# A change to a kernel

A Trainium2 kernel in raw Bass. Each change is traced through the code before it is run; then its result is given, and at the end why.

## The inputs

The reference program's inputs, by name, type and shape:

~~~text
L0_attn_hidden_states: float32 [4, 256, 512]
L0_attn_Wq: float32 [4096, 512]
L0_attn_Wk: float32 [1024, 512]
L0_attn_Wv: float32 [1024, 512]
L0_attn_Wo: float32 [512, 4096]
L0_attn_Wg: float32 [4096, 512]
L0_attn_Win: float32 [32, 512]
L0_attn_dt_bias: float32 [32]
L0_attn_A_log_bias: float32 [32]
L0_attn_gnorm_w: float32 [128]
L0_ffn_router_weight: float32 [64, 512]
L0_ffn_router_bias: float32 [64]
L0_ffn_expert_bias: float32 [64, 512]
L1_attn_in_proj_w: float32 [18560, 512]
L1_attn_conv_w: float32 [10240, 1, 4]
L1_attn_conv_b: float32 [10240]
L1_attn_dt_bias: float32 [128]
L1_attn_A_log: float32 [128]
L1_attn_D: float32 [128]
L1_attn_norm_w: float32 [8192]
L1_attn_out_proj_w: float32 [512, 8192]
L1_ffn_A: float32 [64, 16, 512]
L1_ffn_B: float32 [64, 512, 16]
L1_ffn_Wr: float32 [64, 512]
~~~

## The kernel

This version passes the check below. Parts that the changes do not touch are left out, as marked.

~~~python
from contextlib import ExitStack, contextmanager
import numpy as np
import concourse.bass as bass
from concourse import mybir
F32, F32R, BF16 = mybir.dt.float32, mybir.dt.float32r, mybir.dt.bfloat16
ALU = mybir.AluOpType
ACT = mybir.ActivationFunctionType
AX = mybir.AxisListType
ds = bass.ds
P = 128
NB, SEQ, HID = 4, 256, 512
TOK = NB * SEQ
NT = TOK // P
KC = HID // P
SLAB = 512
HALF = TOK // 2
EPS = 1e-5
HEAD = 32
# ... lines 19 to 23 left out
HH1 = GH1 // 2
# ... lines 25 to 34 left out
def alone(eng):
    eng.nop(nofuse=True)
# ... lines 37 to 40 left out
def bc(ap, shape):
    return ap.unsqueeze(len(shape) - 1).broadcast_to(shape)
# ... lines 43 to 49 left out
def build(nc, d, out):
    K = Core()
    with ExitStack() as ctx:
# ... lines 53 to 57 left out
        def sb(name, shape, dt=F32):
            return ctx.enter_context(nc.sbuf_tensor(name, shape, dt))
# ... lines 60 to 63 left out
        K.SL = [sb(f"slab_lo{i}", [P, KC, SLAB], F32R) for i in range(2)]
        K.RAW = [sb(f"slab_raw{i}", [P, SLAB]) for i in range(KC)]
        K.ident = sb("ident", [P, P])
        K.st6 = sb("stats", [P, NT, 6])
        K.mv = sb("mean_var", [P, NT, 2])
        K.rstd = sb("rstd", [P, NT])
        K.mhalf = sb("minus_half", [P, NT])
        def bank(name):
            return ctx.enter_context(nc.psum_tensor(name, [P, SLAB], F32))
        K.PJ = [bank("proj0"), bank("proj1")]
        K.PT = bank("turned")
        K.PD = bank("decay")
        K.PY = bank("core_y")
        K.PO = bank("core_o")
        K.raw_loaded = [sem(f"raw_loaded{c}") for c in range(KC)]
        K.hi_done, K.lo_done = sem("hi_done"), sem("lo_done")
        K.unit_done = sem("unit_done")
        K.y_ready, K.turned = sem("y_ready"), sem("turned")
        K.ot_hi, K.ot_lo = sem("ot_hi"), sem("ot_lo")
        K.slab = K.unit = K.tile = 0
        S = {n: sem(n) for n in SEMS}
        K.S = S
        setup_phase(nc, K, d)
        sums = [nc.dram_tensor(f"sums{i}", s, F32, kind="Internal").ap() for i, s in enumerate(((NB, 2, H0 * P), (NT, P * P)))]
        bc_scratch = nc.dram_tensor("bc_scratch", (2 * G1 * N1, TOK), F32, kind="Internal").ap()
        with ExitStack() as mem:
            dt0, upto0, left0 = (mem.enter_context(nc.sbuf_tensor(n, [P, NT, H0], F32)) for n in ("dt0", "upto_sum0", "to_last0"))
            with joined(nc, K):
                norm_phase(nc, K, "a", d["w_dt0"], False)
                decay_phase(nc, K, d, 0, sums[0], dt0, [upto0, left0], d["w_kv"][0], 2 * D0)
            attention_phase(nc, K, d, sums[0], dt0, upto0, left0)
        with ExitStack() as mem:
            dt1, upto1 = (mem.enter_context(nc.sbuf_tensor(n, [P, NT, P], F32)) for n in ("dt1", "upto_sum1"))
            from_start = mem.enter_context(nc.sbuf_tensor("from_start", [P, NB, P], F32))
            to_end = mem.enter_context(nc.sbuf_tensor("to_end", [P, NB, P], F32))
            K.CW = mem.enter_context(nc.sbuf_tensor("conv_w", [P, (INTER + 2 * G1 * N1) // P, 4], F32))
            K.CB = mem.enter_context(nc.sbuf_tensor("conv_b", [P, (INTER + 2 * G1 * N1) // P], F32))
            with joined(nc, K):
                norm_phase(nc, K, "b", d["w_r0"], True)
                router_phase(nc, K, d)
                norm_phase(nc, K, "c", d["w_dt1"], True)
                decay_phase(nc, K, d, 1, sums[1], dt1, [upto1, from_start, to_end], d["w_bc"][0], SLAB)
                bc_phase(nc, K, d, bc_scratch)
            mixer_phase(nc, K, d, sums[1], bc_scratch, dt1, upto1, from_start, to_end, out)
SEMS = (
    ["loaded", "loaded2"]
    + [f"{n}_{v}" for v in "abcd" for n in ("stats", "aggr", "rs", "xn", "xnT", "xh", "xl")]
    + [f"{n}_{v}" for v in "01" for n in ("dt_ld", "dt_a", "dt_v", "dt_T", "dt_c", "dt_st")]
    + [f"{n}_{v}" for v in "01" for n in ("rt_ld", "rt_a", "rt_v", "rt_T", "rt_x")]
# ... lines 113 to 119 stand in the diff
)
def load_chunk(K, sp, n, c, src, width=SLAB):
    sp.wait_ge(K.lo_done, HEAD + KC * n + c - (KC - 1))
    sp.dma_start(K.RAW[c][:, 0:width], src).then_inc(K.raw_loaded[c], 16)
def split_hi(nc, K, act, n, par, c, last_unit, width=SLAB, scale=1.0):
    act.wait_ge(K.raw_loaded[c], HEAD + 16 * (n + 1))
    if c == 0:
        act.wait_ge(K.unit_done, HEAD + last_unit)
    if not isinstance(scale, float):
        alone(act)
    nc.scalar.activation(K.SH[par][:, c, 0:width], K.RAW[c][:, 0:width], ACT.Copy,
                         scale=scale).then_inc(K.hi_done, 1)
def split_lo(nc, K, dve, n, par, c, width=SLAB, scale=None):
    dve.wait_ge(K.hi_done, HEAD + KC * n + c + 1)
    hi = K.SH[par][:, c, 0:width].bitcast(F32)
    if scale is None:
        op = nc.vector.tensor_tensor(K.SL[par][:, c, 0:width], K.RAW[c][:, 0:width], hi, ALU.subtract)
    else:
        op = nc.vector.scalar_tensor_tensor(K.SL[par][:, c, 0:width], K.RAW[c][:, 0:width], scale, hi,
                                            ALU.mult, ALU.subtract)
    op.then_inc(K.lo_done, 1)
def unit(nc, K, pe, par, parts, wait_slab=None, wait_tile=None):
    if wait_slab is not None:
        pe.wait_ge(K.lo_done, HEAD + KC * (wait_slab + 1))
    if wait_tile is not None:
        pe.wait_ge(K.ot_lo, HEAD + wait_tile + 1)
    to = K.PJ[par] if isinstance(par, int) else par
    for c in range(KC):
        ah, al, bh, bl = parts(c)
        nc.tensor.matmul(to[:, 0:bh.shape[-1]], al, bh, start=(c == 0), stop=False)
        nc.tensor.matmul(to[:, 0:bh.shape[-1]], ah, bl, start=False, stop=False)
        mm = nc.tensor.matmul(to[:, 0:bh.shape[-1]], ah, bh, start=False, stop=(c == KC - 1))
    mm.then_inc(K.unit_done, 1)
def channel_parts(K, slot, block, half):
    def parts(c):
        a, b = slice(block * P, block * P + P), slice(half * HALF, half * HALF + HALF)
        return K.SH[slot][:, c, a], K.SL[slot][:, c, a], K.XTH[:, c, b], K.XTL[:, c, b]
    return parts
def token_parts(K, slot, t):
    def parts(c):
        a = slice(t * P, t * P + P)
        return K.XTH[:, c, a], K.XTL[:, c, a], K.SH[slot][:, c, :], K.SL[slot][:, c, :]
    return parts
def output_parts(K, slot, t):
    def parts(c):
        return K.OTH[t % 2][:, c, :], K.OTL[t % 2][:, c, :], K.SH[slot][:, c, :], K.SL[slot][:, c, :]
    return parts
def turn_tile(nc, K, pe, m, src, free, count, bank=None):
    bank = K.PT if bank is None else bank
    pe.wait_ge(K.y_ready, HEAD + m + 1)
    pe.wait_ge(free, HEAD + count)
    for r in range(KC):
        tr = nc.tensor.transpose(bank[:, r * P:(r + 1) * P], src[:, r * P:(r + 1) * P], K.ident[:, :])
# ... lines 173 to 184 left out
    S = K.S
# ... lines 186 to 210 left out
def first_loads(K, sp, n, src, width):
    for c in range(KC):
        load_chunk(K, sp, n, c, src[:, c, :], width)
# ... lines 214 to 221 left out
def norm_phase(nc, K, v, src, stats_made):
    S = K.S
# ... lines 224 to 231 left out
    def _(sp):
        first_loads(K, sp, N, src, P)
# ... lines 234 to 262 left out
    def _(pool):
        pool.wait_ge(aggr, HEAD + NT)
        alone(pool)
        nc.gpsimd.tensor_scalar(ve[:, :], K.mv[:, :, 1], EPS, None, ALU.add).then_inc(rs, 1)
        pool.wait_ge(rs, HEAD + 1)
        alone(pool)
# ... lines 269 to 290 left out
def tiles_rstd(nc, K, pool, v, k, ve):
    a, b = RSTD_OF[k]
    pool.wait_ge(K.S[f"aggr_{v}"], HEAD + b)
    alone(pool)
    nc.gpsimd.tensor_scalar(ve[:, a:b], K.mv[:, a:b, 1], EPS, None, ALU.add).then_inc(K.S[f"rs_{v}"], 1)
    pool.wait_ge(K.S[f"rs_{v}"], HEAD + 2 * k + 1)
    alone(pool)
# ... lines 298 to 318 left out
def decay_phase(nc, K, d, layer, sums, dtk, turned, first, first_width):
    S = K.S
# ... lines 321 to 324 left out
    def sb(name, shape, dt=F32):
        return mem.enter_context(nc.sbuf_tensor(f"{name}_{layer}", shape, dt))
# ... lines 327 to 332 left out
    bias, alog, ea = sb("bias", [P, 1]), sb("alog", [P, 1]), sb("ea", [P, 1])
    block = K.block
    @block.sync
    def _(sp):
        sp.dma_start(bias[:, :], d[f"dt_bias{layer}"]).then_inc(ld, 16)
# ... lines 338 to 343 left out
        if layer:
            sp.dma_start(sums.rearrange("t (h i) -> h t i", i=P), G[:, :].rearrange("h (t i) -> h t i", i=P)).then_inc(st, 16)
        else:
            for b in range(NB):
                sp.dma_start(sums[b].rearrange("c (h i) -> h c i", i=P),
# ... lines 349 to 351 left out
    def _(pe):
# ... lines 353 to 355 left out
        if layer == 0:
            for src, ready, bank in ((q, DT_READY, K.PT), (G, G_READY, K.PD), (R, R_READY, K.PO)):
                pe.wait_ge(vv, HEAD + ready)
                for i in range(2):
                    tr = nc.tensor.transpose(bank[:, i * P:(i + 1) * P], src[:, i * P:(i + 1) * P], K.ident[:, :])
                tr.then_inc(tt, 1)
        else:
            for use, (src, ready) in enumerate(((q, DT_READY), (G, G_READY))):
                pe.wait_ge(vv, HEAD + ready)
                for i, bank in enumerate((K.PT, K.PD)):
                    if use:
                        pe.wait_ge(cc, HEAD + i + 1)
                    for t in range(4):
                        at = 4 * i + t
                        tr = nc.tensor.transpose(bank[:, t * P:(t + 1) * P], src[:, at * P:(at + 1) * P], K.ident[:, :])
# ... lines 371 to 377 left out
    def _(act):
        first_hi(nc, K, act, N + 1, U, first_width)
        act.wait_ge(ld, HEAD + 32)
        nc.scalar.activation(ea[:, :], alog[:, :], ACT.Exp).then_inc(av, 1)
        for b in range(2 if layer else NB):
            half = b if layer else b // 2
            act.wait_ge(K.unit_done, HEAD + U + half + 1)
            if layer:
                nc.scalar.activation(z[:, half * HALF:(half + 1) * HALF], K.PJ[half][:, :], ACT.Identity,
                                     bias=bias[:, :]).then_inc(av, 1)
            else:
                at = slice(b * H0, (b + 1) * H0)
                nc.scalar.activation(z[at, :], K.PJ[half][at, (b % 2) * SEQ:(b % 2 + 1) * SEQ], ACT.Identity,
                                     bias=bias[at, :]).then_inc(av, 1)
        act.wait_ge(vv, HEAD + 1)
        nc.scalar.activation(e[:, :], dd[:, :], ACT.Exp).then_inc(av, 1)
# ... lines 394 to 396 left out
        nc.scalar.activation(R[:, :], dd[:, :], ACT.Exp, scale=-1.0).then_inc(av, 1)
        if layer == 0:
            for k, (dst, bank, sign) in enumerate(((dtk, K.PT, 1.0), (turned[0], K.PD, 1.0), (turned[1], K.PO, -1.0))):
                act.wait_ge(tt, HEAD + k + 1)
                nc.scalar.activation(dst[:, :, :].rearrange("p (b i) h -> p i b h", i=2),
                                     bank[:, 0:2 * P].rearrange("p (i b h) -> p i b h", i=2, b=NB), ACT.Copy, scale=sign).then_inc(cc, 1)
        else:
            upto, from_start, to_end = turned
            for i, bank in enumerate((K.PT, K.PD)):
                act.wait_ge(tt, HEAD + i + 1)
                nc.scalar.activation(dtk[:, 4 * i:4 * i + 4, :], bank[:, :].rearrange("p (t h) -> p t h", t=4), ACT.Copy).then_inc(cc, 1)
            for i, bank in enumerate((K.PT, K.PD)):
                src = bank[:, :].rearrange("p (t h) -> p t h", t=4)
                act.wait_ge(tt, HEAD + 2 + i + 1)
                nc.scalar.activation(from_start[:, 2 * i:2 * i + 2, :], src[:, 1::2, :], ACT.Exp)
                nc.scalar.activation(upto[:, 4 * i:4 * i + 4, :], src, ACT.Copy).then_inc(cc, 1)
            act.wait_ge(tt, HEAD + 5)
            nc.scalar.activation(to_end[:, :, :].rearrange("p b h -> p (b h)"), K.PT[:, :], ACT.Exp, scale=-1.0).then_inc(cc, 1)
# ... lines 415 to 454 left out
def attention_phase(nc, K, d, sums, dtk, upto, left):
    S = K.S
    N, U, T = K.slab, K.unit, K.tile
    SLOTS, OFF = 28, 12
# ... lines 459 to 461 left out
    split.update({OFF + c: [(3, c)] for c in range(4)})
    split.update({OFF + 11 + c: [(4, c)] for c in range(4)})
    ended = {1: 0, 2: 4, 3: 12, 4: OFF + 11}
    slab_of = {"k": 0, "v": 0, "q": 1, "g": 2, "o": 3}
    out_slot = {t: OFF + GATE_OUT.index(("o", t)) for t in range(NT)}
    pairs = [(b, p) for b in range(NB) for p in range(3)]
    PAIRS = len(pairs)
    with ExitStack() as mem:
        def sb(name, shape, dt=F32):
            return mem.enter_context(nc.sbuf_tensor(f"at_{name}", shape, dt))
        TB = [K.PT, K.PD]
# ... lines 473 to 480 left out
        EX = [sb(f"ex{i}", [P, REP0, P]) for i in range(2)]
# ... lines 482 to 489 left out
        GB = [sb(f"g_all{b}", [P, 2, REP0, P]) for b in range(NB)]
# ... lines 491 to 496 left out
        def load_slab(sp, n, kind, g, c):
            if kind == 0:
                load_chunk(K, sp, n, c, d["w_kv"][ds(g, 1), :, c, :].rearrange("g p n -> (g p) n"), 256)
            else:
                w = d[{1: "w_q", 2: "w_g", 3: "w_o"}[kind]]
                load_chunk(K, sp, n, c, w[ds(g, 1), :, c, :].rearrange("g p n -> (g p) n"))
        @block.sync
        def _(sp):
# ... lines 505 to 507 left out
            def round_(g, last):
# ... lines 509 to 512 left out
                for b in range(NB):
                    for it in range(2):
                        src = sums[b, it:it + 1, ds(REP0 * P * g, REP0 * P)].broadcast_to([P, REP0 * P])
                        sp.dma_start(GB[b][:, it, :, :].rearrange("p h n -> p (h n)"), src).then_inc(S["at_rows"], 16)
# ... lines 517 to 519 left out
                if not last:
# ... lines 521 to 526 left out
        def _(pe):
# ... lines 528 to 551 left out
            def round_(g):
                n, m = N + 4 * g, T + NT * g
                for s, (kind, i) in enumerate(units):
# ... lines 555 to 561 left out
                    r = s - OFF
# ... lines 563 to 594 left out
        def hi(act, n, g, j, c):
            u = U if (j == 0) else U + SLOTS * g + ended[j]
            split_hi(nc, K, act, n + j, (N + j) % 2, c, u, width=256 if j in (0, 4) else SLAB,
                     scale=gnorm[:, :] if j == 3 else 1.0)
        def lo(dve, n, j, c):
            split_lo(nc, K, dve, n + j, (N + j) % 2, c, width=256 if j in (0, 4) else SLAB,
                     scale=gnorm[:, :] if j == 3 else None)
        @block.scalar
        def _(act):
            act.wait_ge(S["at_ld"], HEAD + 48)
            def round_(g, last):
                n, u, m = N + 4 * g, U + SLOTS * g, T + NT * g
                for s, (kind, i) in enumerate(units):
                    for j, c in split.get(s, []):
                        if not (last and j == 4):
# ... lines 610 to 615 left out
                    r = s - OFF
# ... lines 617 to 625 left out
                    for k in range(PAIRS):
                        if PAIR0[k] == r:
# ... lines 628 to 631 left out
                            alone(act)
                            for h in range(REP0):
                                src, head = GB[b][:, it, h, :], ds(REP0 * g + h, 1)
                                if p == 1:
                                    ex = nc.scalar.activation(EX[k % 2][:, h, :], src, ACT.Exp, bias=left[:, jt, head])
                                else:
                                    rl = nc.scalar.activation(EX[k % 2][:, h, :], src, ACT.Relu, bias=upto[:, jt, head], scale=-1.0)
                            if p != 1:
                                rl.then_inc(S["at_rl"], 1)
                                act.wait_ge(S["at_rl"], HEAD + 8 * g + 2 * b + (p == 2) + 1)
                                ex = EX[k % 2][:, :, :].rearrange("p h n -> p (h n)")
                                ex = nc.scalar.activation(ex, ex, ACT.Exp, scale=-1.0)
# ... lines 644 to 648 left out
                    elif kind == "g":
                        act.wait_ge(K.unit_done, HEAD + u + s + 1)
                        act.wait_ge(K.turned, HEAD + m + before(i) + 1)
                        nc.scalar.activation(GT[i % GRING][:, :], K.PJ[s % 2][:, :], ACT.Tanh, scale=0.5).then_inc(S["at_th"], 1)
# ... lines 653 to 660 left out
        def _(dve):
            dve.wait_ge(S["at_ld"], HEAD + 48)
            def round_(g, last):
                n, u, m = N + 4 * g, U + SLOTS * g, T + NT * g
                for s, (kind, i) in enumerate(units):
                    for j, c in split.get(s, []):
                        if not (last and j == 4):
                            lo(dve, n, j, c)
                    r = s - OFF
# ... lines 670 to 689 left out
                    if kind == "k" or kind == "q":
# ... lines 691 to 694 left out
                        src = K.PJ[s % 2][:, :].rearrange("p (b n) -> p b n", b=2)
                        A, B = (x.rearrange("p (b n) -> p b n", b=2) for x in (ropeA[q % 3][:, :], ropeB[q % 2][:, :]))
                        h = D0 // 2
                        nc.vector.tensor_tensor(A, src, cos[:, :].unsqueeze(1).broadcast_to([P, 2, SEQ]), ALU.mult)
                        nc.vector.tensor_tensor(B[0:h], src[h:P], sin[h:P, :].unsqueeze(1).broadcast_to([h, 2, SEQ]), ALU.mult)
                        nc.vector.tensor_tensor(B[h:P], src[0:h], sin[0:h, :].unsqueeze(1).broadcast_to([h, 2, SEQ]),
# ... lines 701 to 705 left out
                    elif kind == "o":
                        dve.wait_ge(K.unit_done, HEAD + u + s + 1)
                        nc.vector.tensor_tensor(K.X[:, i, :], K.PJ[s % 2][:, :], K.X[:, i, :], ALU.add).then_inc(S["at_x"], 1)
                        if last:
# ... lines 710 to 715 left out
        def _(pool):
            def round_(g):
                m = T + NT * g
                for s, (kind, i) in enumerate(units):
                    r = s - OFF
                    if r in YSLOT:
                        t = YSLOT.index(r)
                        pool.wait_ge(S["at_ss"], HEAD + NT * g + t + 1)
                        alone(pool)
                        nc.gpsimd.tensor_scalar(rinv[t % 2][:, :], ss[t % 2][:, :], 4.0 / D0, 4 * EPS, ALU.mult, ALU.add).then_inc(S["at_p"], 1)
                        pool.wait_ge(S["at_p"], HEAD + 2 * (NT * g + t) + 1)
                        alone(pool)
# ... lines 728 to 730 left out
                        alone(pool)
                        gt = GT[t % GRING][:, :].rearrange("p (h n) -> p h n", h=REP0)
                        nc.gpsimd.tensor_tensor(gt, gt, bc(rinv[t % 2][:, :], [P, REP0, D0]), ALU.mult).then_inc(K.y_ready, 1)
                    for k in range(PAIRS):
                        if PAIR0[k] == r and pairs[k][1] != 1:
                            pool.wait_ge(S["at_m"], HEAD + PAIRS * g + k + 1)
                            alone(pool)
# ... lines 738 to 740 left out
                    for t in range(NT):
                        if YSLOT[t] - 2 == r:
                            pool.wait_ge(S["at_v"], HEAD + 2 * g + t // 4 + 1)
                            pool.wait_ge(S["at_y"], HEAD + (NT * g + (t - 2 if t % 2 == 0 else t - 3)))
                            alone(pool)
                            nc.gpsimd.tensor_tensor(XC[t % 4][:, :, :], V[:, t:t + 1, :].broadcast_to([P, REP0, D0]),
                                                    bc(dtk[:, t, ds(REP0 * g, REP0)], [P, REP0, D0]), ALU.mult).then_inc(S["at_xc"], 1)
                    if kind == "k" or kind == "q":
                        q = rotation(s)
                        pool.wait_ge(S["at_ra"], HEAD + 10 * g + q + 1)
                        alone(pool)
                        nc.gpsimd.tensor_tensor(ropeA[q % 3][:, :], ropeA[q % 3][:, :], ropeB[q % 2][:, :], ALU.add).then_inc(S["at_sum"], 1)
                    if 1 <= s < 13 and units[s - 1][0] in "kq":
                        q = rotation(s - 1)
                        pool.wait_ge(S["at_qh"], HEAD + 10 * g + q + 1)
                        alone(pool)
# ... lines 757 to 763 left out
def router_phase(nc, K, d):
    S = K.S
# ... lines 766 to 768 left out
    def sb(name, shape, dt=F32):
        return mem.enter_context(nc.sbuf_tensor(f"rt0_{name}", shape, dt))
    bias = sb("bias", [P, 1])
# ... lines 772 to 779 left out
    banks4 = [K.PJ[0], K.PJ[1], K.PY, K.PD]
    block = K.block
    @block.sync
    def _(sp):
        sp.dma_start(bias[:, :], d["router_bias"]).then_inc(ld, 16)
# ... lines 785 to 809 left out
    def _(act):
        act.wait_ge(ld, HEAD + 48)
        for half in range(2):
            act.wait_ge(K.unit_done, HEAD + U + half + 1)
            nc.scalar.activation(scT[:, half * HALF:(half + 1) * HALF], K.PJ[half][:, :], ACT.Identity,
                                 bias=bias[:, :]).then_inc(av, 1)
# ... lines 816 to 820 left out
        nc.scalar.activation(E[:, :, :], LG[:, :, :], ACT.Exp).then_inc(av, 1)
# ... lines 822 to 824 left out
        for t in range(NT):
            nc.scalar.activation(K.X[:, t, :], K.X[:, t, :], ACT.Identity, bias=shift[:, t:t + 1],
                                 scale=gain[:, t:t + 1]).then_inc(av, 1)
    @block.vector
    def _(dve):
# ... lines 830 to 839 left out
        step(nc.vector.tensor_tensor(LG[:, :, :], LG[:, :, :], top[:, :, 0:1].broadcast_to([P, NT, NE]),
# ... lines 841 to 866 left out
def adapter_router(nc, K, d, block, mem, gates, room, XN, XTB, XT_PREV, room_read, room_reads):
    S = K.S
    av, vv, tt, xs = (S[f"{n}_1"] for n in ("rt_a", "rt_v", "rt_T", "rt_x"))
    N, U = K.slab, K.unit
    def sb(name, shape, dt=F32):
        return mem.enter_context(nc.sbuf_tensor(f"rt1_{name}", shape, dt))
# ... lines 873 to 898 left out
    def _(act):
# ... lines 900 to 915 left out
        nc.scalar.activation(E, LG, ACT.Exp).then_inc(av, 1)
    @block.vector
    def _(dve):
# ... lines 919 to 940 left out
        step(nc.vector.tensor_tensor(LG, LG, top[:, :, 0:1].broadcast_to([P, NT, NE]), ALU.subtract))
# ... lines 942 to 956 left out
def conv_start(nc, act, acc, bankp, cw3, cb, inc):
    nc.scalar.activation(acc[:, :], bankp[:, :], ACT.Identity, bias=cb, scale=cw3).then_inc(inc, 1)
# ... lines 959 to 966 left out
def bc_phase(nc, K, d, scratch):
    S = K.S
# ... lines 969 to 995 left out
    def _(act):
        with act.Fori(0, 2) as i:
            for j in range(2):
                for u in range(9):
# ... lines 1000 to 1003 left out
                    if u < 8:
                        act.wait_ge(K.unit_done, HEAD + U + n + 1)
                        act.wait_ge(S[f"bc_st{u % 4}"], HEAD + 16 * (4 * i + 2 * j + u // 4))
                        alone(act)
                        conv_start(nc, act, acc[u % 4], banks[u % 4], K.CW[:, ds(blk + u % 4, 1), 3], K.CB[:, ds(blk + u % 4, 1)], S["bc_a"])
                    if u > 0:
                        act.wait_ge(S["bc_tap"], HEAD + 3 * n)
                        nc.scalar.activation(acc[(u - 1) % 4][:, :], acc[(u - 1) % 4][:, :], ACT.Silu, scale=2.0).then_inc(S["bc_cm"], 1)
    @block.vector
    def _(dve):
        with dve.Fori(0, 2) as i:
            for j in range(2):
                for u in range(9):
                    n = 16 * i + 8 * j + u
                    blk = first_block + 8 * i + 4 * j
                    if u < KC:
                        split_lo(nc, K, dve, N + 2 * i + j + 1, (N + j + 1) % 2, u)
                    if u < 8:
                        dve.wait_ge(S["bc_a"], HEAD + n + 1)
                        conv_taps(nc, dve, acc[u % 4], banks[u % 4], [K.CW[:, ds(blk + u % 4, 1), k] for k in range(3)], S["bc_tap"], 3 * n)
    K.slab += 4
    K.unit += 32
def mixer_phase(nc, K, d, sums, scratch, dtk, upto, from_start, to_end, out):
    S = K.S
    N, U, T = K.slab, K.unit, K.tile
    SLOTS, OFF = 24, 8
    units = [("x", i) for i in range(8)] + GATE_OUT
    split = {2 * c: [(1, c)] for c in range(4)}
    split.update({OFF + c: [(2, c)] for c in range(4)})
    split.update({OFF + 11: [(3, 0), (3, 1)], OFF + 12: [(3, 2)], OFF + 13: [(3, 3)]})
    ended = {1: 0, 2: 8, 3: OFF + 11}
    slab_of = {"x": 0, "g": 1, "o": 2}
    out_slot = {t: OFF + GATE_OUT.index(("o", t)) for t in range(NT)}
    HW = HH1 * P1
    POOL_SILU = 6
    COLS = 4
    gain = 1.0 / (INTER // G1)
    XT_PREV = [0, 0, 0, 1, 2, 3, 4, 5]
    XN_AT = {OFF + 12: (0, 1), OFF + 13: (2, 3), OFF + 14: (4,), OFF + 15: (5,)}
    XT_AT = {OFF + 14: (0, 1), OFF + 15: (2, 3)}
    with ExitStack() as mem:
        def sb(name, shape, dt=F32):
            return mem.enter_context(nc.sbuf_tensor(f"mx_{name}", shape, dt))
        PD = [K.PD, mem.enter_context(nc.psum_tensor("mx_decay1", [P, SLAB], F32))]
        PX = mem.enter_context(nc.psum_tensor("mx_normed", [P, SLAB], F32))
        TB = [K.PT, PX]
        def turned_in(last, s, t):
            return K.PT if last and s == 1 and t == 7 else TB[t % 2]
        XTB = [PX, PD[0], PD[1], PX, PD[0], PD[1], PX, PD[0]]
        XB = [K.PJ[0], PD[1], K.PJ[1], K.PY, PD[1], K.PJ[0], K.PJ[1], K.PY]
        HS = sb("HS", [P, NT, HW])
        ACC = sb("ACC", [P, NT, HID])
        BT, CT = sb("BT", [P, TOK]), sb("CT", [P, TOK])
        CBM = sb("CBM", [P, NT, P])
        CBO = sb("CBO", [P, NB, P])
        acc = [sb(f"acc{i}", [P, HALF]) for i in range(3)]
        th = sb("th", [P, HALF])
        M = [sb(f"m{i}", [P, 4, P]) for i in range(4)]
        XCH = [sb(f"xch{i}", [P, HH1, P1]) for i in range(2)]
        XD = [sb(f"xd{i}", [P, HH1, P1]) for i in range(2)]
        TO = sb("to", [P, HW])
        HD = [sb(f"hd{i}", [P, HW]) for i in range(2)]
        acc.append(HD[1])
        TH = [th, TO]
# ... lines 1068 to 1074 stand in the diff
        ve = sb("var_eps", [P, NT])
        XN = [x[:, i * SLAB:(i + 1) * SLAB] for x in (BT, CT) for i in range(2)]
        block = mem.enter_context(nc.Block())
        def whole(ap):
            return ap.rearrange("g p n -> (g p) n")
        @block.sync
        def _(sp):
            def slab(q, j):
# ... lines 1083 to 1100 stand in the diff
                    slab(q, 1)
                    if s == 0:
                        sp.wait_ge(K.unit_done, HEAD + U + 2 * SLOTS * g)
# ... lines 1104 to 1118 stand in the diff
        @block.tensor
        def _(pe):
            def product(q, s, t):
                b = t // 2
                pe.wait_ge(S["mx_m"], HEAD + 16 * q + 2 * t + 2)
                pe.wait_ge(S["mx_xc"], HEAD + NT * q + t + 1)
                pe.wait_ge(S["mx_yb"], HEAD + NT * q + t)
                if t == 0:
                    pe.wait_ge(S["mx_tap"], HEAD + 3 * NT * (q + 1))
                for h in range(HH1):
                    for e in range(COLS):
                        part = slice(e * P // COLS, (e + 1) * P // COLS)
                        mm = nc.tensor.matmul(K.PY[part, h * P1:(h + 1) * P1], M[(2 * t + h // 4) % 4][:, h % 4, part],
                                              XCH[t % 2][:, h, :], start=True, stop=True)
                mm.then_inc(S["mx_y"], 1)
                if t % 2:
                    pe.wait_ge(S["mx_xd"], HEAD + NB * q + b + 1)
                    pe.wait_ge(S["mx_to"], HEAD + NB * q + b)
                    nc.tensor.matmul(K.PO[:, :], CBO[:, b, :], XD[b % 2][:, :, :], start=True, stop=True).then_inc(S["mx_pof"], 1)
            def half(g, s, last):
                q = 2 * g + s
                n, m = N + 3 * q, T + NT * q
                for sl, (kind, i) in enumerate(units):
                    r = sl - OFF
                    if last and s == 1:
                        for t in XT_AT.get(sl, ()):
                            tile_xt_turn(nc, K, pe, "d", t, XN[t % 4], XTB[t], XT_PREV[t])
                    if r in TURN:
                        t = TURN.index(r)
                        free, count = (K.ot_lo, m + t - 1) if t >= 2 else (S["mx_hs"], NT * q + 8)
                        if last and s == 1 and t == 7:
                            count = m + 7
                        turn_tile(nc, K, pe, m + t, GT[t % GRING], free, count, turned_in(last, s, t))
                    if 4 <= sl < 12:
                        u = sl - 4
                        pe.wait_ge(S["mx_cm"], HEAD + NT * q + u + 1)
                        if u == 0:
                            pe.wait_ge(K.ot_lo, HEAD + m)
                        elif u >= 2:
                            pe.wait_ge(S["mx_hs"], HEAD + NT * q + u - 1)
                        for k in range(4):
                            tr = nc.tensor.transpose(TB[u % 2][:, k * P:(k + 1) * P], acc[u % 4][:, k * P:(k + 1) * P], K.ident[:, :])
                        tr.then_inc(S["mx_hsT"], 1)
                    if s == 0 and sl in (4, 6):
                        i4 = (sl - 4) // 2
                        pe.wait_ge(S["mx_bc"], HEAD + 32 * (g + 1))
                        if i4 == 0:
                            pe.wait_ge(S["mx_to"], HEAD + NB * q)
                        pe.wait_ge(S["mx_cb"], HEAD + 2 * g + i4)
                        for k in range(4):
                            tk = slice((4 * i4 + k) * P, (4 * i4 + k + 1) * P)
                            mm = nc.tensor.matmul(K.PO[:, k * P:(k + 1) * P], BT[:, tk], CT[:, tk], start=True, stop=True)
                        mm.then_inc(S["mx_a"], 1)
                    if s == 0 and sl == 8:
                        pe.wait_ge(S["mx_cb"], HEAD + 2 * g + 2)
                        for b in range(NB):
                            mm = nc.tensor.matmul(K.PO[:, b * P:(b + 1) * P], BT[:, 2 * b * P:(2 * b + 1) * P],
                                                  CT[:, (2 * b + 1) * P:(2 * b + 2) * P], start=True, stop=True)
                        mm.then_inc(S["mx_a"], 1)
                    if r in YSLOT:
                        t = YSLOT.index(r)
                        if s == 0 and t == 0:
                            pe.wait_ge(S["mx_bt"], HEAD + g + 1)
                        product(q, s, t)
                    pk, pi = units[sl - 2]
                    if sl in (0, 2):
                        pe.wait_ge(S["mx_acc1" if s == 0 else "mx_acc0"], HEAD + (NT * g + (7 if sl == 0 else 8) - (NT if s == 0 else 0)))
                    elif sl == 1:
                        pe.wait_ge(S["mx_m"], HEAD + 16 * q)
                    elif sl == 3:
                        pe.wait_ge(S["mx_yb"], HEAD + NT * q)
                    elif sl < 10:
                        pe.wait_ge(S["mx_tap"], HEAD + 3 * (NT * q + (1, 0, 2, 3, 5, 6)[sl - 4] + 1))
                    elif pk == "g":
                        pe.wait_ge(S["mx_gate"], HEAD + NT * q + pi + 1)
                    else:
                        pe.wait_ge(S["mx_acc0" if s == 0 else "mx_acc1"], HEAD + NT * g + pi + 1)
                    slot, w = (N + s + slab_of[kind]) % 2, n + slab_of[kind]
                    if kind == "x":
                        unit(nc, K, pe, XB[i], channel_parts(K, slot, i % 4, i // 4), wait_slab=w)
                    elif kind == "g":
                        unit(nc, K, pe, sl % 2, token_parts(K, slot, i), wait_slab=w)
                    else:
                        unit(nc, K, pe, sl % 2, output_parts(K, slot, i), wait_slab=w, wait_tile=m + i)
            with pe.Fori(0, G1 - 1) as g:
                for s in range(2):
                    half(g, s, False)
            for s in range(2):
                half(G1 - 1, s, True)
        def channel_scale(q, j, c):
            return NW[:, ds(4 * q + c, 1)] if j == 2 else None
# ... lines 1210 to 1215 stand in the diff
                for sl, (kind, i) in enumerate(units):
                    r = sl - OFF
                    for j, c in split.get(sl, []):
                        w = channel_scale(q, j, c)
                        split_hi(nc, K, act, n + j, (N + s + j) % 2, c, u0 + ended[j], scale=1.0 if w is None else w,
                                 width=P if last and s == 1 and j == 3 else SLAB)
                    if r in TURN:
                        t = TURN.index(r)
                        prev = u0 + out_slot[t - 2] + 1 if t >= 2 else u0 - SLOTS + out_slot[t + 6] + 1
                        tile_hi(nc, K, act, m + t, t, prev, turned_in(last, s, t))
                        if s == 0 and t == 0:
                            act.wait_ge(S["mx_rs"], HEAD + 3 * NT * g)
                        act.wait_ge(S["mx_q"], HEAD + NT * q + t)
                        act.wait_ge(S["mx_cm"], HEAD + NT * (q + 1))
                        nc.scalar.activation(TH[0][:, :], GT[t % GRING][:, :], ACT.Square,
                                             accum_out=SSQ[:, s, t:t + 1]).then_inc(S["mx_q"], 1)
                    if 4 <= sl < 12:
                        u = sl - 4
                        act.wait_ge(S["mx_hsT"], HEAD + NT * q + u + 1)
                        act.wait_ge(S["mx_hd"], HEAD + NT * q)
                        nc.scalar.activation(HS[:, 4 * (u // 4):4 * (u // 4) + 4, (u % 4) * P:(u % 4 + 1) * P],
                                             TB[u % 2][:, :].rearrange("p (t n) -> p t n", t=4), ACT.Copy).then_inc(S["mx_hs"], 1)
                    if s == 0 and sl == 8:
                        act.wait_ge(S["mx_a"], HEAD + 3 * g + 3)
# ... lines 1240 to 1257 stand in the diff
                    if kind == "x":
                        act.wait_ge(K.unit_done, HEAD + u0 + sl + 1)
                        act.wait_ge(S["mx_hsT"], HEAD + NT * q + max(sl - 3, 0))
                        if i == 3:
                            act.wait_ge(K.y_ready, HEAD + m)
                        blk = 4 * q + i % 4
                        alone(act)
                        conv_start(nc, act, acc[sl % 4], XB[i], K.CW[:, ds(blk, 1), 3], K.CB[:, ds(blk, 1)], S["mx_p"])
                    elif kind == "g":
                        act.wait_ge(K.unit_done, HEAD + u0 + sl + 1)
                        act.wait_ge(K.turned, HEAD + m + before(i) + 1)
                        nc.scalar.activation(GT[i % GRING][:, :], K.PJ[sl % 2][:, :], ACT.Tanh, scale=0.5).then_inc(S["mx_gth"], 1)
                    elif s == 0:
                        act.wait_ge(K.unit_done, HEAD + u0 + sl + 1)
                        act.wait_ge(S["mx_x"], HEAD + NT * g)
                        nc.scalar.activation(ACC[:, i, :], K.PJ[sl % 2][:, :], ACT.Copy).then_inc(S["mx_acc0"], 1)
                    if 1 <= sl < 9:
                        act.wait_ge(S["mx_tap"], HEAD + 3 * (NT * q + sl))
                        act.wait_ge(S["mx_cm"], HEAD + NT * q + sl - 2)
                        if sl == 1:
                            act.wait_ge(S["mx_q"], HEAD + NT * q)
# ... lines 1279 to 1284 stand in the diff
            for s in range(2):
                half(G1 - 1, s, True)
        @block.vector
        def _(dve):
            dve.wait_ge(S["mx_ld"], HEAD + 48)
            def half(g, s, last):
                q = 2 * g + s
                n, u0, m = N + 3 * q, U + SLOTS * q, T + NT * q
                for sl, (kind, i) in enumerate(units):
                    r = sl - OFF
                    for j, c in split.get(sl, []):
                        split_lo(nc, K, dve, n + j, (N + s + j) % 2, c, scale=channel_scale(q, j, c),
                                 width=P if last and s == 1 and j == 3 else SLAB)
                    if r in TURN:
                        t = TURN.index(r)
                        tile_lo(nc, K, dve, m + t, t, turned_in(last, s, t))
                    if s == 0 and sl in (4, 6):
                        i4 = (sl - 4) // 2
                        dve.wait_ge(S["mx_a"], HEAD + 3 * g + i4 + 1)
                        nc.vector.tensor_tensor(CBM[:, 4 * i4:4 * i4 + 4, :], K.PO[:, :].rearrange("p (t n) -> p t n", t=4),
                                                tri[:, :].unsqueeze(1).broadcast_to([P, 4, P]), ALU.mult).then_inc(S["mx_cb"], 1)
                    if r in YSLOT:
                        t = YSLOT.index(r)
                        b = t // 2
                        dve.wait_ge(S["mx_y"], HEAD + NT * q + t + 1)
                        dve.wait_ge(S["mx_hd"], HEAD + NT * q + t + 1)
                        nc.vector.tensor_tensor(HD[t % 2][:, :], K.PY[:, :], HD[t % 2][:, :], ALU.add).then_inc(S["mx_yb"], 1)
                        if t % 2:
                            dve.wait_ge(S["mx_pof"], HEAD + NB * q + b + 1)
                            dve.wait_ge(K.y_ready, HEAD + m + t - 2 + 1)
                            if t == 1:
                                dve.wait_ge(S["mx_cm"], HEAD + NT * (q + 1))
                            nc.vector.tensor_tensor(TO[:, :].rearrange("p (h n) -> p h n", h=HH1), K.PO[:, :].rearrange("p (h n) -> p h n", h=HH1),
                                                    bc(from_start[:, b, ds(HH1 * q, HH1)], [P, HH1, P1]), ALU.mult).then_inc(S["mx_to"], 1)
                    if r in SCORE1:
                        t = SCORE1.index(r)
                        for k in range(2):
                            dve.wait_ge(S["mx_e"], HEAD + 16 * q + 2 * t + k + 1)
                            dve.wait_ge(S["mx_y"], HEAD + NT * q + t - 1)
                            nc.vector.tensor_tensor(M[(2 * t + k) % 4][:, :, :], PD[k][:, :].rearrange("p (h n) -> p h n", h=4),
                                                    CBM[:, t:t + 1, :].broadcast_to([P, 4, P]), ALU.mult).then_inc(S["mx_m"], 1)
                    if kind == "x":
                        dve.wait_ge(S["mx_p"], HEAD + NT * q + i + 1)
                        blk = 4 * q + i % 4
                        conv_taps(nc, dve, acc[sl % 4], XB[i], [K.CW[:, ds(blk, 1), k] for k in range(3)], S["mx_tap"], 3 * (NT * q + i))
                    if 1 + POOL_SILU <= sl < 9:
                        dve.wait_ge(S["mx_th"], HEAD + NT * q + sl)
                        dve.wait_ge(S["mx_cm"], HEAD + NT * q + sl - 1)
                        a = acc[(sl - 1) % 4][:, :]
                        nc.vector.scalar_tensor_tensor(a, TH[(sl - 1) % 2][:, :], 1.0, a, ALU.add, ALU.mult).then_inc(S["mx_cm"], 1)
                    if last and s == 1:
# ... lines 1336 to 1341 left out
                    elif kind == "o" and s == 1:
# ... lines 1343 to 1349 left out
                        if last:
# ... lines 1351 to 1353 left out
                    if last and s == 1:
# ... lines 1355 to 1364 left out
        def _(pool):
            pool.wait_ge(S["mx_ld"], HEAD + 48)
            def half(g, s, last):
                q = 2 * g + s
                m = T + NT * q
                heads = ds(HH1 * q, HH1)
                for sl in range(SLOTS):
                    r = sl - OFF
                    if 1 <= sl < 1 + POOL_SILU:
                        pool.wait_ge(S["mx_th"], HEAD + NT * q + sl)
                        alone(pool)
                        a = acc[(sl - 1) % 4][:, :]
                        w = TH[(sl - 1) % 2][:, :]
                        nc.gpsimd.tensor_tensor(w, w, a, ALU.mult).then_inc(S["mx_pt"], 1)
                        pool.wait_ge(S["mx_pt"], HEAD + POOL_SILU * q + sl)
                        alone(pool)
                        nc.gpsimd.tensor_tensor(a, w, a, ALU.add).then_inc(S["mx_cm"], 1)
                    if last and s == 1 and sl == OFF + 12:
                        tiles_rstd(nc, K, pool, "d", 0, ve)
                    if r in YSLOT:
# ... lines 1385 to 1387 left out
                        if t % 2:
                            pool.wait_ge(S["mx_to"], HEAD + NB * q + b + 1)
                            alone(pool)
# ... lines 1391 to 1393 left out
                        alone(pool)
                        nc.gpsimd.tensor_tensor(GT[t % GRING][:, :], GT[t % GRING][:, :], HD[t % 2][:, :], ALU.mult).then_inc(K.y_ready, 1)
                    if s == 1 and r in TURN:
                        t = TURN.index(r)
                        pool.wait_ge(S["mx_q"], HEAD + NT * q + t + 1)
                        alone(pool)
                        nc.gpsimd.tensor_tensor(ms[:, t:t + 1], SSQ[:, 0, t:t + 1], SSQ[:, 1, t:t + 1], ALU.add).then_inc(S["mx_rs"], 1)
                        pool.wait_ge(S["mx_rs"], HEAD + 3 * (NT * g + t) + 1)
                        alone(pool)
# ... lines 1403 to 1405 left out
                        alone(pool)
                        nc.gpsimd.tensor_tensor(R1[:, t:t + 1], ms[:, t:t + 1], K.mhalf[:, 0:1], ALU.pow).then_inc(S["mx_rs"], 1)
                    if r in SCORE1:
                        t = SCORE1.index(r)
                        b = t // 2
                        hs = HS[:, t, :].rearrange("p (h n) -> p h n", h=HH1)
                        pool.wait_ge(S["mx_hs"], HEAD + NT * q + 4 * (t // 4 + 1))
                        pool.wait_ge(S["mx_y"], HEAD + NT * q + t - 1)
                        alone(pool)
                        nc.gpsimd.tensor_tensor(XCH[t % 2][:, :, :], hs, bc(dtk[:, t, heads], [P, HH1, P1]), ALU.mult).then_inc(S["mx_xc"], 1)
                        if t % 2 == 0:
                            pool.wait_ge(S["mx_xc"], HEAD + NT * q + t + 1)
                            pool.wait_ge(S["mx_pof"], HEAD + NB * q + b - 1)
                            alone(pool)
                            nc.gpsimd.tensor_tensor(XD[b % 2][:, :, :], XCH[t % 2][:, :, :], bc(to_end[:, b, heads], [P, HH1, P1]),
                                                    ALU.mult).then_inc(S["mx_xd"], 1)
                        pool.wait_ge(K.y_ready, HEAD + m + t - 1)
                        if t == 1:
                            pool.wait_ge(S["mx_hsT"], HEAD + NT * (q + 1))
                        alone(pool)
                        nc.gpsimd.tensor_tensor(HD[t % 2][:, :].rearrange("p (h n) -> p h n", h=HH1), hs, bc(DB[:, heads], [P, HH1, P1]),
                                                ALU.mult).then_inc(S["mx_hd"], 1)
                    if last and s == 1 and sl in (OFF + 13, OFF + 14):
                        tiles_rstd(nc, K, pool, "d", sl - OFF - 12, ve)
# ... lines 1430 to 1441 left out
        adapter_phase(nc, K, d, gates, out, block, GT, [K.PY, PX, PD[0], PD[1], K.PJ[0], K.PJ[1]])
# ... lines 1443 to 1445 left out
def adapter_phase(nc, K, d, gates, out, block, GT, first_banks):
    S = K.S
    N, U, T = K.slab, K.unit, K.tile
    SLOTS = 16
# ... lines 1450 to 1534 left out
def layout(a):
# ... lines 1536 to 1542 left out
    return {
        "x": a["L0_attn_hidden_states"].reshape(TOK, HID),
        "ident": np.eye(P, dtype=np.float32),
        "tri": np.triu(np.ones((P, P), np.float32)),
# ... lines 1547 to 1559 left out
        "D": np.broadcast_to(a["L1_attn_D"], (P, H1)), "norm_w": a["L1_attn_norm_w"].reshape(INTER // P, P).T,
# ... lines 1561 to 1565 left out
    sb = B.transpose(0, 2, 1).reshape(2, KC, P, HID).transpose(0, 2, 1, 3)
# ... lines 1567 to 1577 left out
~~~

## The check

Each version is built for the chip and then run in the instruction-level simulator with its race detector on. The run must end, and the outputs must be finite and agree with the reference within bounds. A version can fail by a data race, a semaphore race, a deadlock, NaN or inf, wrong values, a read of memory that it has not written, or a refusal by the build. The simulator fills memory that was never written with NaN and refuses most reads of bytes that still belong to an earlier tile.

## Change 1, to the kernel above

~~~diff
--- before.py
+++ after.py
@@ -113,7 +113,7 @@
     + ["at_ld", "at_rows", "at_ra", "at_rope", "at_sum", "at_qh", "at_vT", "at_v", "at_vTT", "at_xc", "at_pair", "at_e", "at_m",
        "at_mask", "at_y", "at_th", "at_gate", "at_yg", "at_sq", "at_ss", "at_p", "at_x", "at_rl"]
     + ["bc_ld", "bc_a", "bc_tap", "bc_cm", "bc_st0", "bc_st1", "bc_st2", "bc_st3"]
-    + ["mx_ld", "mx_bc", "mx_row0", "mx_row1", "mx_row2", "mx_row3", "mx_a", "mx_tap", "mx_th", "mx_cm", "mx_hsT", "mx_pt", "mx_hs",
+    + ["mx_ld", "mx_bc", "mx_row0", "mx_row1", "mx_row2", "mx_row3", "mx_row4", "mx_a", "mx_tap", "mx_th", "mx_cm", "mx_hsT", "mx_pt", "mx_hs",
        "mx_pof", "mx_cb", "mx_bt", "mx_e", "mx_m", "mx_xc", "mx_hd", "mx_xd", "mx_y", "mx_yb",
        "mx_to", "mx_gth", "mx_gate", "mx_q", "mx_rs", "mx_acc0", "mx_acc1", "mx_x", "mx_p", "mx_sum", "mx_rl"]
     + ["ad_gate", "ad_st"]
@@ -1068,7 +1068,10 @@
         GT = [sb(f"gate{i}", [P, SLAB]) for i in range(GRING)]
         K.OTH = [sb(f"oth{i}", [P, KC, P], F32R) for i in range(2)]
         K.OTL = [sb(f"otl{i}", [P, KC, P], F32R) for i in range(2)]
-        GB = [sb(f"g_all{i}", [P, HH1, P]) for i in range(4)]
+        GB = [sb(f"g_all{i}", [P, HH1, P]) for i in range(5)]
+        ROW_OF = [0, 1, 2, 3, 4, 0, 1, 2]
+        EARLY = {sl: (sl // 2 + 1, sl % 2) for sl in range(8)}
+        NEXT = {OFF + 13: (0, 0), OFF + 14: (0, 1)}
         tri = sb("tri", [P, P])
         DB, NW = sb("DB", [P, H1]), sb("NW", [P, INTER // P])
         SSQ, ms, R1 = sb("ssq", [P, 2, NT]), sb("ms", [P, NT]), sb("r1", [P, NT])
@@ -1083,18 +1086,18 @@
                 w = d[("w_x", "w_gate", "w_out")[j % 3]]
                 for c in range(KC):
                     load_chunk(K, sp, N + 3 * q + j, c, whole(w[ds(q + (j == 3), 1), :, c, :]))
-            def row_load(q, t):
-                sp.wait_ge(S["mx_e"], HEAD + 16 * q + 2 * t - 6)
-                sp.dma_start(GB[t % 4][:, :, :].rearrange("p h n -> p (h n)"), sums[t:t + 1, ds(HH1 * P * q, HH1 * P)]
-                             .broadcast_to([P, HH1 * P])).then_inc(S[f"mx_row{t % 4}"], 16)
-            sp.dma_start(tri[:, :], d["tri"]).then_inc(S["mx_ld"], 16)
+            def row_load(q, t, read):
+                sp.wait_ge(S["mx_e"], HEAD + 16 * q + read)
+                i = ROW_OF[t]
+                sp.dma_start(GB[i][:, :, :].rearrange("p h n -> p (h n)"), sums[t:t + 1, ds(HH1 * P * q, HH1 * P)]
+                             .broadcast_to([P, HH1 * P])).then_inc(S[f"mx_row{i}"], 16)
             sp.dma_start(DB[:, :], d["D"]).then_inc(S["mx_ld"], 16)
             sp.dma_start(NW[:, :], d["norm_w"]).then_inc(S["mx_ld"], 16)
             for k in range(4):
                 sp.wait_ge(S[f"bc_st{k}"], HEAD + 16 * 8)
             sp.wait_ge(S["dt_st_1"], HEAD + 16)
-            for t in range(4):
-                row_load(0, t)
+            for t in range(5):
+                row_load(0, t, 0)
             def group(g, last):
                 for s in range(2):
                     q = 2 * g + s
@@ -1104,15 +1107,15 @@
                         sp.dma_start(BT[:, :], scratch[ds(g * P, P), :]).then_inc(S["mx_bc"], 16)
                         sp.dma_start(CT[:, :], scratch[ds(g * P + G1 * N1, P), :]).then_inc(S["mx_bc"], 16)
                     slab(q, 2)
-                    for t in range(4, NT):
-                        row_load(q, t)
+                    for t in range(5, NT):
+                        row_load(q, t, 2 * (t - 5) + 2)
                     if last and s == 1:
                         for c in range(KC):
                             load_chunk(K, sp, N + 3 * q + 3, c, d["w_r1"][:, c, :], P)
                     else:
                         slab(q, 3)
-                        for t in range(4):
-                            row_load(q + 1, t)
+                        for t, reader in ((3, 3), (4, 4), (0, 5), (1, 6), (2, 7)):
+                            row_load(q + 1, t, 2 * reader + 2 - 16)
             with sp.Fori(0, G1 - 1) as g:
                 group(g, False)
             group(G1 - 1, True)
@@ -1210,6 +1213,14 @@
         @block.scalar
         def _(act):
             act.wait_ge(S["mx_ld"], HEAD + 48)
+            def differences(q, t, k):
+                i = ROW_OF[t]
+                act.wait_ge(S[f"mx_row{i}"], HEAD + (32 * q + 16 * (1 + (t >= 5)) if i < 3 else 16 * (q + 1)))
+                alone(act)
+                for h in range(4 * k, 4 * k + 4):
+                    rl = nc.scalar.activation(GB[i][:, h, :], GB[i][:, h, :], ACT.Relu,
+                                              bias=upto[:, t, ds(HH1 * q + h, 1)], scale=-1.0)
+                rl.then_inc(S["mx_rl"], 1)
             def half(g, s, last):
                 q = 2 * g + s
                 n, u0, m = N + 3 * q, U + SLOTS * q, T + NT * q
@@ -1240,18 +1251,16 @@
                         nc.scalar.activation(CBO[:, :, :].rearrange("p b n -> p (b n)"), K.PO[:, :], ACT.Copy).then_inc(S["mx_bt"], 1)
                     if r in SCORE1:
                         t = SCORE1.index(r)
-                        act.wait_ge(S[f"mx_row{t % 4}"], HEAD + 32 * q + 16 * (t // 4 + 1))
+                        if t >= 5:
+                            for k in range(2):
+                                differences(q, t, k)
                         for k in range(2):
                             act.wait_ge(S["mx_m"], HEAD + 16 * q + 2 * t + k - 1)
                             if t == 0 and k == 1:
                                 act.wait_ge(S["mx_tap"], HEAD + 3 * (NT * q + 5))
-                            alone(act)
-                            for h in range(4):
-                                rl = nc.scalar.activation(PD[k][:, h * P:(h + 1) * P], GB[t % 4][:, 4 * k + h, :], ACT.Relu,
-                                                          bias=upto[:, t, ds(HH1 * q + 4 * k + h, 1)], scale=-1.0)
-                            rl.then_inc(S["mx_rl"], 1)
                             act.wait_ge(S["mx_rl"], HEAD + 16 * q + 2 * t + k + 1)
-                            nc.scalar.activation(PD[k][:, :], PD[k][:, :], ACT.Exp, scale=-1.0).then_inc(S["mx_e"], 1)
+                            nc.scalar.activation(PD[k][:, :], GB[ROW_OF[t]][:, 4 * k:4 * k + 4, :].rearrange("p h n -> p (h n)"), ACT.Exp,
+                                                 scale=-1.0).then_inc(S["mx_e"], 1)
                     if last and s == 1:
                         for t in XT_AT.get(sl, ()):
                             tile_xt_hi(nc, K, act, "d", t, XTB[t])
@@ -1279,6 +1288,12 @@
                         if sl == 2:
                             act.wait_ge(S["mx_sum"], HEAD + NB * q)
                         nc.scalar.activation(TH[(sl - 1) % 2][:, :], acc[(sl - 1) % 4][:, :], ACT.Tanh).then_inc(S["mx_th"], 1)
+                    if sl in EARLY:
+                        differences(q, *EARLY[sl])
+                    if sl in NEXT and not (last and s == 1):
+                        differences(q + 1, *NEXT[sl])
+            for k in range(2):
+                differences(0, 0, k)
             with act.Fori(0, G1 - 1) as g:
                 for s in range(2):
                     half(g, s, False)
~~~

### Trace

1. The hunks in order.
 - `SEMS`: adds `"mx_row4"`.
 - Tiles: `GB` grows from 4 to 5 tensors `[P, HH1, P]`, and `ROW_OF`, `EARLY` and `NEXT` are new; `tri = sb("tri", [P, P])` stays.
 - Sync, start: `row_load` takes `read` and uses `ROW_OF[t]`; the line `sp.dma_start(tri[:, :], d["tri"]).then_inc(S["mx_ld"], 16)` is among the removed ones; five rows are loaded at the start instead of four.
 - Sync, `group`: rows 5 to 7 are loaded in the half, then five rows for q+1 in the order 3, 4, 0, 1, 2.
 - Scalar: new `differences`, a Relu in place in `GB[i]`, counted on `mx_rl`.
 - Scalar, `SCORE1`: the Relu into `PD[k]` is gone, and Exp now reads `GB` and writes `PD[k]`.
 - Scalar, end of slot: `EARLY` and `NEXT` calls, and two calls before the loop.

2. `mx_row4`: declared in `SEMS`, and `S = {n: sem(n) for n in SEMS}` creates it. `row_load` increments `mx_row{i}` for i in 0..4, and `differences` waits on the same names. No name is missing. One more semaphore is small growth; the count of all of them rests on omitted lines.

3. Fifth `GB`: HH1 * P fp32 per partition are added. `HH1 = GH1 // 2`, with `GH1` in an omitted line; `h // 4` over two `M` tiles and the two `PD` banks imply HH1 = 8, so 4096 bytes per partition. Several tile lists are omitted, so the total cannot be formed.

4. Row slots. Slot 0 serves t = 0 and 5, slot 1 serves 1 and 6, slot 2 serves 2 and 7, and slots 3 and 4 serve one tile each.
 - q=0, t=5 loads after `mx_e` >= HEAD + 2, which are the two Exps of t=0 reading slot 0. Tile 6 uses 4 and tile 7 uses 6, the ends of t=1 and t=2.
 - For q+1: t=3 waits 16(q+1) + 8 - 16 = 16q + 8, the end of t=3; t=4 waits 16q + 10; t=0 waits 16q + 12, the end of t=5; t=1 waits 16q + 14; t=2 waits 16q + 16.
 Could a load overwrite a row not yet read by Exp? Each `mx_e` count named is incremented by the very Exp that reads that slot, and the increment rides on the engine instruction. The reuse is ordered.

5. Arrival counts. Slot 0 gets 16 for (q=0, t=0) and 32 for (q=0, t=5), then 48 for (q=1, t=0). `32 * q + 16 * (1 + (t >= 5))` gives 16, 32, 48. Slots 3 and 4 get 16 per half, matching `16 * (q + 1)`. Do two loads share a semaphore in flight? The load of t=5 is issued only after `mx_e` 2, which follows `differences(0, 0, k)` and its wait for 16, so no.

6. `mx_rl` counts. Before the loop: (0,0), (0,1) give 1, 2. Slots 0 to 7 of a half give (1,0) through (4,1), counts 3 to 10. Tiles 5 to 7 in `SCORE1` give 11 to 16. The consumer waits `16 * q + 2 * t + k + 1`: t=0, k=0 waits 1; t=4, k=1 waits 10; t=7, k=1 waits 16. `NEXT` adds 17 and 18 at OFF + 13 and OFF + 14. This order needs `SCORE1[7]` no later than OFF + 13, and `SCORE1` is in an omitted line, so that part stays open.

7. Waits that went with the removed block: the `mx_row` wait and `alone(act)` moved into `differences`; the `mx_m` and `mx_tap` waits still precede the Exp that writes `PD[k]`. The Relu outputs are read by the Exp after a wait on `mx_rl`, so the same-engine read after write is covered. Exp from SBUF fp32 into PSUM fp32 is legal on ScalarE, since the Trainium skill's PSUM page allows 4-byte writes. Each `PD[k]` is [P, 512] fp32, one bank.

8. `mx_ld`: who still increments it? The old sync code had three DMAs of 16: `tri`, `DB` and `NW`. The new code prints
 `sp.dma_start(DB[:, :], d["D"]).then_inc(S["mx_ld"], 16)` and
 `sp.dma_start(NW[:, :], d["norm_w"]).then_inc(S["mx_ld"], 16)`.
 The removed `tri` line does not come back: the added lines of that hunk are the `row_load` body and the `for t in range(5)` loop only. So the semaphore rises by 32 in all.

9. Who waits? `act.wait_ge(S["mx_ld"], HEAD + 48)`, kept as context in the scalar hunk; `dve.wait_ge(S["mx_ld"], HEAD + 48)`; `pool.wait_ge(S["mx_ld"], HEAD + 48)`. Could the missing 16 come from elsewhere? The sync block of the mixer is printed whole between the kernel and the hunks, and it holds no other `mx_ld`. The scalar block is also printed, with no DMA. The omitted mixer lines of Vector and GpSimd stand after their own waits for 48, so an increment there could not release them. The tensor block shows no DMA. The base `HEAD` is consistent: three DMAs made exactly 48 in the passing version. The threshold was not lowered to 32.

10. Followed to the failure: Scalar, Vector and GpSimd each stop at their first instruction of the mixer block. Sync issues the first five rows, whose threshold is HEAD + 0, then slab loads. `load_chunk` waits on `lo_done`, which Vector increments in `split_lo`, so Sync soon stalls. The tensor queue waits for `lo_done` in `unit` or earlier. Nothing remaining can raise `mx_ld` from HEAD + 32 to HEAD + 48, so the hang is independent of timing.

11. A second fault lies behind it: `tri` is read by the multiply that makes `CBM` and has no printed writer now. That multiply sits after Vector's wait for 48 and is never reached.

12. Ranking: the missing `mx_ld` increment is certain on every schedule and is met at entry to the mixer's compute queues. The unwritten `tri` comes later, and the space total and `SCORE1` order stay open. The forecast is a deadlock: three engines would wait for 48 where only 32 can come.

Verdict before the run: it deadlocks (chance of passing: 2 in 100).

### Result

The version deadlocked.

~~~text
DeadlockException: Deadlock detected!
simulate(): machine quiescent with 5 timeline(s) still parked — deadlock:
  The program has branches, so an instruction said to be still to come may never run.
  Core 0: PL is stuck at I-13416 (RegisterMove): mx_ld (Sem194) is 64 and must be >= 80. Everything found on this core that adds to it has run; SP I-5329 (DMACopy, kernel.py:1095) is the last in program order.
  Core 0: ACT is stuck at I-9063 (EventSemaphore, just before kernel.py:1221): mx_ld (Sem194) is 64 and must be >= 80. Everything found on this core that adds to it has run; SP I-5329 (DMACopy, kernel.py:1095) is the last in program order.
  Core 0: DVE is stuck at I-11779 (RegisterMove, just before kernel.py:136): mx_ld (Sem194) is 64 and must be >= 80. Everything found on this core that adds to it has run; SP I-5329 (DMACopy, kernel.py:1095) is the last in program order.
  Core 0: PE is stuck at I-5849 (RegisterAlu, just before kernel.py:1163): mx_cm (Sem204) is 32 and must be >= 33. PL I-13435 (TensorTensor, kernel.py:1396) would add 1, but comes 7 instructions after I-13416, where PL is stuck; 31 more instructions would add to it.
  Core 0: SP is stuck at I-5416 (DMACopy, kernel.py:123): lo_done (Sem105) is 192 and must be >= 193. DVE I-11794 (TensorTensor, kernel.py:136) would add 1, but comes 3 instructions after I-11779, where DVE is stuck; 63 more instructions would add to it.
~~~

## Trying a fix

Steps 8 to 10 found this. With `HEAD` = 32, the `DB` and `NW` loads bring `mx_ld` to 64, while PL, ACT and DVE need 80. The repair restores the dropped `tri` load; lowering the three waits would leave step 11's unwritten `tri`.

~~~diff
--- before.py
+++ after.py
@@ -1092,4 +1092,5 @@
                 sp.dma_start(GB[i][:, :, :].rearrange("p h n -> p (h n)"), sums[t:t + 1, ds(HH1 * P * q, HH1 * P)]
                              .broadcast_to([P, HH1 * P])).then_inc(S[f"mx_row{i}"], 16)
+            sp.dma_start(tri[:, :], d["tri"]).then_inc(S["mx_ld"], 16)
             sp.dma_start(DB[:, :], d["D"]).then_inc(S["mx_ld"], 16)
             sp.dma_start(NW[:, :], d["norm_w"]).then_inc(S["mx_ld"], 16)
~~~

Three loads of 16 lift `mx_ld` from 32 to 80, releasing the three engines, and `tri` is written before the multiply into `CBM`. The run got past allocation, so the fifth `GB` fits. The row slots and `mx_rl` counts agree on the printed lines. The remaining risk is `SCORE1`, which is left out: its last slot must come no later than OFF + 13. The old use of these slots makes that likely. Chance of passing: 90 in 100.

The patched version passed the check.

The pass confirms that the restored `tri` load lets all three engines enter the mixer, and it also gives `tri` its writer. The patch cures the fault, adds no waits and gives up no part of the change. It does not show the patched version on a chip, where it was not run. The forecast's word on `SCORE1` was a guess at a left-out line; the pass agrees with it.

## Why change 1 failed

A wait can be met only if the start value plus every increment that can still arrive reaches the threshold. That follows from `wait_ge` in the code, and the Trainium skill's DMA page gives the 16 per DMA. Before the change three loads on `mx_ld` matched `HEAD + 48` exactly, with none to spare. On a chip the same three waits could not be met, so the failing version would hang too (not run).

The trace in hindsight. Steps 8 and 9 decided it.

Step 10 is false in one place: "The tensor queue waits for `lo_done` in `unit` or earlier". PE passed the `x` units of the first four slots and stopped at `pe.wait_ge(S["mx_cm"], HEAD + NT * q + u + 1)`, with u = 0 and q = 0. Its claim that Sync stalls on `lo_done` matches the message.

The second fault, in step 11, follows from the same deleted line and was never reached; the patched version has the write. The doubts of steps 3 and 6, space and the `SCORE1` order, rested on left-out lines. The build got past the first, and the patched version passed with `EARLY` and `NEXT` unchanged, so neither made the check fail.

To carry over. When an edit deletes an instruction that increments a semaphore, such as a constant's load, check whether it is still issued elsewhere. If it is not, add up the remaining increments against every wait on that semaphore, and look for reads of what the instruction wrote.
